# A change to a kernel

A Trainium2 kernel in raw Bass for eight cores. Each change is traced through the code before it is run; then its result is given, and at the end why.

## The inputs

From the reference program:

~~~python
kernel_name = 'mk_macaron_d1_jaxref_2048_f2dcb5'
~~~

The reference program's inputs, by name, type and shape, before any split over the cores:

~~~text
L0_attn_x: float32 [16, 2048, 2048]
L0_attn_q_kernel: float32 [2048, 2048]
L0_attn_k_kernel: float32 [2048, 512]
L0_attn_v_kernel: float32 [2048, 512]
L0_attn_out_kernel: float32 [2048, 2048]
L0_ffn_in_gamma: float32 [2048]
L0_ffn_in_beta: float32 [2048]
L0_ffn_agg_w: float32 [2048, 2048]
L0_ffn_agg_b: float32 [2048]
L0_ffn_pn_gamma: float32 [2048]
L0_ffn_pn_beta: float32 [2048]
L0_ffn_d1_w: float32 [2048, 8192]
L0_ffn_d1_b: float32 [8192]
L0_ffn_d2_w: float32 [8192, 2048]
L0_ffn_d2_b: float32 [2048]
L0_ffn_bc_w: float32 [2048, 2048]
L0_ffn_bc_b: float32 [2048]
L0_ffn_gate_w: float32 [2048, 2048]
L0_ffn_gate_b: float32 [2048]
L0_ffn_out_gamma: float32 [2048]
L0_ffn_out_beta: float32 [2048]
~~~

## The kernel

This version passes the check below. Parts that the changes do not touch are left out, as marked.

~~~python
import math
from contextlib import ExitStack
import numpy as np
import concourse.bass as bass
import concourse.mybir as mybir
from concourse.bass_utils import run_bass_kernel_spmd
F32 = mybir.dt.float32
BF16 = mybir.dt.bfloat16
AF = mybir.ActivationFunctionType
ALU = mybir.AluOpType
AX = mybir.AxisListType.X
TWO_PI = 2.0 * math.pi
TWO_PI_A = 6.28125
TWO_PI_B = float(np.float32(TWO_PI - TWO_PI_A))
TWO_PI_C = float(np.float32(TWO_PI - TWO_PI_A - TWO_PI_B))
PI_LO = float(np.nextafter(np.float32(math.pi), np.float32(0)))
ROUND = 12582912.0
INV_FREQ = (np.float32(1.0) / np.power(np.float32(10000.0), np.arange(0, 128, 2, dtype=np.float32)
                                       / np.float32(128))).astype(np.float32)
S, T, D, HF, HD, NH, NKV, KSTEPS = 2, 2048, 2048, 8192, 128, 16, 4, 4
G = NH // NKV
KT = D // 128
TT = T // 128
NT = S * TT
KVW = NKV * HD
EXP_SHIFT = 16.0
NB = NT // 4
NU = NB * NH
NJ = NU * 8
# ... lines 30 to 36 stand in the diff
RING = (6, 4)
GATE_FROM = 12
GATE_LAST = 112
KEPT = range(18, 32)
PART = len(KEPT) // 2
def block(L):
    if L < 8:
        return "agg", 0, L
    if L >= NBLK - 8:
        return "bc", 0, L - (NBLK - 8)
    ks, i = divmod(L - 8, 64)
    return ("d1", ks, i) if i < 32 else ("d2", ks, i - 32)
def cast_block(f, L):
    return f == 0 and L >= NBLK - 8
def kept(f, L):
    stage, ks, i = block(L)
    return KEPT.index(i) if f == 0 and stage == "d2" and ks and i in KEPT else None
def chain_steps():
    idle = [("idle",)] * 2
    def norm(key, turn):
        yield ("stats", key)
        yield from idle
        yield ("mean", key)
        yield ("dev", key)
        yield ("norm", key)
        if turn is not None:
            yield from idle
            yield ("turn", turn)
            yield ("copy", turn)
            yield from idle
    yield from norm("x", None)
    yield from norm("in", 0)
    for L in range(NBLK):
        stage, ks, i = block(L)
        if stage == "d1" and i == 0:
# ... lines 72 to 107 left out
    out, before = {}, {}
# ... lines 109 to 144 left out
def thought_uses():
    for f in range(2):
        turned = "TA"[f]
        for step in STEPS[f]:
            if step[0] == "lout":
                yield ("acc", f, "last"), "A", "v"
            elif step[0] == "mean":
                yield ("ls", f, step[1]), "A", "v"
            elif step[0] == "turn":
                yield ("tr", f, step[1]), turned, "v"
            elif step[0] == "turnh":
                yield ("h", f, step[1], step[2]), turned, "v"
            elif step[0] == "block":
# ... lines 158 to 160 left out
                elif stage != "d1" and i == 0:
# ... lines 162 to 165 left out
    filled, emptied, before, last, n = {}, {}, {}, {}, {"v": 0, "a": 0}
# ... lines 167 to 170 left out
        before[key] = last.get(bank)
# ... lines 172 to 174 left out
def gate_chunks():
    out, q, total = [], 0, NT * 4
    for L in range(NBLK):
        if L < GATE_FROM:
            upto = 0
        elif L < FIRST:
# ... lines 181 to 206 left out
def acc_done(J):
    u, j = divmod(J, 8)
    return u * 8 + max(j, 1)
def build_nc():
# ... lines 211 to 218 left out
    for name, shape in [
        ("qk", [D, NH * HD]), ("kk", [D, KVW]), ("vk", [D, KVW]), ("ok", [NH * HD, D]),
# ... lines 221 to 233 left out
    vd = dint("vd", [S, NKV, 128, TT, HD], BF16)
    sgd = dint("sgd", [S, T, D], BF16)
    gwv, qkv_, kkv, vkv, okv = (w[k].rearrange("(a p) n -> p a n", p=128)
                                for k in ("gw", "qk", "kk", "vk", "ok"))
    def rows_of(t, n):
        return t[n // TT, (n % TT) * 128:(n % TT) * 128 + 128, :]
# ... lines 240 to 249 left out
    with ExitStack() as st:
# ... lines 251 to 294 left out
        wbig = sb("wbig", [128, KT, D], BF16)
# ... lines 296 to 332 left out
        with ExitStack() as sc:
# ... lines 334 to 336 left out
            cosT = sb2("cosT", [128, TT, 64])
            sinT = sb2("sinT", [128, TT, 64])
            wkv = sb2("wkv", [128, KT, 2 * KVW], BF16)
# ... lines 340 to 346 left out
            vq = sb2("vq", [128, NKV, 4, HD], BF16)
# ... lines 348 to 352 left out
            with ExitStack() as sc2:
                def sb2t(n, s, d=F32):
                    return sc2.enter_context(nc.sbuf_tensor(n, s, d))
                ang, rnd, red, pos = (sb2t(n, [128, TT, 64])[:, :, :] for n in ("ang", "rnd", "red", "pos"))
            qk = sb2("qkb", [128, 2, D + KVW], BF16)
# ... lines 358 to 360 left out
        with ExitStack() as sc:
# ... lines 362 to 365 left out
            with ExitStack() as sc2:
                kr = sc2.enter_context(nc.sbuf_tensor("kr", [128, 2, T], BF16))
                vr = sc2.enter_context(nc.sbuf_tensor("vr", [128, 2, TT, HD], BF16))
# ... lines 369 to 399 left out
        d_wb = sem("d_wb")
# ... lines 401 to 403 left out
        d_gw = [sem(f"d_gw{i}") for i in range(4)]
# ... lines 405 to 437 left out
        d_wkv = sem("d_wkv")
# ... lines 439 to 443 left out
        d_vs = sem("d_vs")
# ... lines 445 to 456 left out
        a_pj = sem("a_pj")
# ... lines 458 to 513 left out
        def home(f, L):
# ... lines 515 to 518 left out
            if i < 8:
                return wbig[:, 2 * i:2 * i + 2, :]
# ... lines 521 to 535 left out
        def to_block(chain):
            while True:
                step = next(chain)
                if step[0] == "block":
                    stage, ks, i = block(step[1])
                    if stage == "d1" and i % 8 == 7:
                        next(chain)
                    return
        def tile_at(n):
            s, qb = BLOCKS[n // 4]
            return s * TT + qb * 4 + TILES[n % 4]
# ... lines 547 to 556 left out
        def prog_sync():
# ... lines 558 to 568 left out
            def thought(f):
# ... lines 570 to 597 left out
                def load_last_kv(g):
                    s, kv = divmod(g, NKV)
# ... lines 600 to 602 left out
                    e.dma_start(t["win"][:, g % 3, 1, :], vd[s, kv].rearrange("p i d -> p (i d)")).then_inc(
# ... lines 604 to 607 left out
                else:
                    for s in range(S):
                        e.dma_start(t["win"][:, 3, s, :], qd[s * TT + TT - 1].rearrange(
# ... lines 611 to 613 left out
                for step in STEPS[f]:
# ... lines 615 to 617 left out
                    elif step[0] == "lred":
# ... lines 619 to 621 left out
                    elif step == ("copy", 0):
                        e.wait_ge(v_tn, f * 6 + 1)
                        load_norm(f, ("png", "pnb"))
                    elif step[0] == "block":
                        if f == 0 and step[1] + 4 < FIRST:
                            load_units(step[1] + 4)
                        if f == 0 and 8 <= step[1] + 2 < FIRST:
                            store(step[1] + 2)
                        for L in LOADS_AT[f][step[1]]:
                            load(L)
                    yield step
            def store_sig(n):
                e.wait_ge(v_sg, n + 1)
                e.dma_start(rows_of(sgd, n), sg[:, n % 2, :]).then_inc(d_sg[n % 2], 16)
            def ffn1():
                e.wait_ge(g_zero, 2)
                load_last(0, x_in)
                load_norm(0, ("ing", "inb"))
                chain = thought(0)
                for L in range(NBLK):
                    to_block(chain)
                    for q in GATE[L]:
                        n, c = divmod(q, 4)
                        if c == 1 and n:
                            store_sig(n - 1)
                        if q == NT * 4 - 1:
                            store_sig(NT - 1)
                for i in range(2):
                    e.wait_ge(d_sg[i], 16 * (NT // 2))
            def proj():
                def load(n):
                    sl = n % 3
                    if n >= 3:
                        e.wait_ge(a_l1, n - 2)
                        e.wait_ge(d_x1[sl], 16 * (n // 3))
                    e.dma_start(x2t[:, sl, :], rows_of(x_in, n)).then_inc(d_xa[sl], 16)
                    if n >= 2:
                        e.wait_ge(v_x1, n - 1)
                    e.dma_start(sg2[:, n % 2, :], rows_of(sgd, n)).then_inc(d_sl[n % 2], 16)
                def store_x1(n):
                    e.wait_ge(v_x1, n + 1)
                    e.dma_start(rows_of(xs1, n), x2t[:, n % 3, :]).then_inc(d_x1[n % 3], 16)
                def store_qkv(m):
                    s, it = divmod(m, TT)
                    e.wait_ge(a_tr, TURNED["q1", m][1])
                    e.dma_start(qd[m], qT[:, :, :]).then_inc(d_qs, 16)
                    if m % 4 == 3:
                        e.wait_ge(a_tr, TURNED["k", m][1])
                        e.dma_start(kd[s, :, :, (it - 3) * 128:(it + 1) * 128].rearrange(
                            "k d t -> d k t"), kq[:, :, :]).then_inc(d_ks, 16)
                        e.wait_ge(a_pj, 6 * m + 6)
                        e.dma_start(vd[s, :, :, it - 3:it + 1, :].rearrange("k p i d -> p k (i d)"),
                                    vq[:, :, :, :].rearrange("p k i d -> p k (i d)")).then_inc(d_vs, 16)
                load(0)
                load(1)
                store_x1(0)
                load(2)
                store_x1(1)
                for n in range(NT + 1):
                    if n + 3 < NT:
                        load(n + 3)
                    if n + 2 < NT:
                        store_x1(n + 2)
                    if n:
                        store_qkv(n - 1)
                e.wait_ge(d_qs, 16 * NT)
                e.wait_ge(d_ks, 16 * (NT // 4))
                e.wait_ge(d_vs, 16 * (NT // 4))
                for i in range(3):
                    e.wait_ge(d_x1[i], 16 * len(range(i, NT, 3)))
            def attend():
                def load_group(g):
                    b, kv = divmod(g, NKV)
                    s, qb = BLOCKS[b]
                    n0 = s * TT + qb * 4
                    sl = g % 2
                    if g >= 2:
                        e.wait_ge(p_s, (g - 1) * 64)
                    e.dma_start(kr[:, sl, :], kd[s, kv]).then_inc(d_k[sl], 16)
                    e.dma_start(qr[:, sl, :, :, :].rearrange("d n h t -> d n (h t)"),
                                qd[n0:n0 + 4, :, kv * 4:kv * 4 + 4, :].rearrange(
                                    "n d h t -> d n (h t)")).then_inc(d_q[sl], 16)
                    if g >= 2:
                        e.wait_ge(p_pv, (g - 1) * 32)
                    e.dma_start(vr[:, sl, :, :], vd[s, kv]).then_inc(d_v[sl], 16)
                def load_x(n):
                    if n >= 2:
                        e.wait_ge(d_xo[n % 2], 16 * (n // 2))
                    e.dma_start(xa[:, n % 2, :], rows_of(xs1, tile_at(n))).then_inc(d_xr[n % 2], 16)
                def store_x(n):
                    e.wait_ge(v_op, 4 * n + 4)
                    e.dma_start(rows_of(xs2, tile_at(n)), xa[:, n % 2, :]).then_inc(d_xo[n % 2], 16)
                def load_piece(q):
                    c, t = divmod(q, 4)
                    if q == 8:
                        e.wait_ge(p_s, 2 * NJ)
                        e.wait_ge(p_pv, NJ)
                    elif q < 8 and q % 4 == 0:
# ... lines 720 to 732 stand in the diff
                        load_group(g + 1)
                    if i == 4 and g >= 5:
                        store_x(g - 5)
                        if g - 3 < NT - 4:
                            load_x(g - 3)
                    if J >= CHAIN_FROM:
                        next(chain, None)
                store_x(NT - 5)
                for _ in chain:
                    pass
                arrive(e)
                for q in range(16):
                    load_piece(q)
            def last_out_and_ffn2():
                def store_piece(q):
                    c, t = divmod(q, 4)
                    e.wait_ge(v_op, 4 * (NT - 4) + q + 1)
                    e.dma_start(rows_of(xs2, tile_at(NT - 4 + t))[:, c * 512:(c + 1) * 512], piece(q)).then_inc(
                        d_to, 16)
                def load(n):
                    sl = n % 6
                    if n == 3:
                        e.wait_ge(d_to, 256)
                    if n >= 6:
                        e.wait_ge(d_y[sl], 16 * (n // 6))
                    e.dma_start(x4[sl], rows_of(xs2, n)).then_inc(d_x4[sl], 16)
                def store(n):
                    e.wait_ge(v_y, n + 1)
                    e.dma_start(rows_of(y_out, n), x4[n % 6]).then_inc(d_y[n % 6], 16)
                for n in range(3):
                    load(n)
                for q in range(16):
                    store_piece(q)
                for n in range(NT + 3):
# ... lines 767 to 779 left out
        def prog_pool():
# ... lines 781 to 791 left out
            for i, c in enumerate((HD / D, 1.0 / KVW, HD * 1e-6, 1e-6)):
# ... lines 793 to 811 left out
            def thought(f):
                t = spaces[f]
                def load(L):
                    if not cast_block(f, L):
                        return
                    slot, ld, val = win_sem(f, L)
                    wait_slot(e, f, L)
                    e.dma_start(home(f, L), block_fp32(L)).then_inc(ld, 16)
                i = 0
                for step in STEPS[f]:
                    if step[0] == "dev":
                        i += 1
                        e.wait_ge(v_ve, f * 6 + i)
                        e.tensor_tensor(t["tq"][:, 2:3], t["tq"][:, 1:2], pw[:, 0:1],
                                        ALU.pow).then_inc(g_tr, 1)
                    elif step[0] == "block":
                        for L in LOADS_AT[f][step[1]]:
                            load(L)
                    yield step
            def load_out(g, b):
                e.dma_start(g[:, :], w["outg"][None, :].broadcast_to([128, D])).then_inc(d_out, 16)
                e.dma_start(b[:, :], w["outb"][None, :].broadcast_to([128, D])).then_inc(d_out, 16)
            def gate_ln(n):
                e.wait_ge(v_st, n + 1)
                if n:
                    e.wait_ge(g_ln, n)
                rsqrt(mv[:, n % 2, 1:2], mv[:, n % 2, 0:1], sA[:, n, 0:1], sA[:, n, 1:2], 1e-5, g_ln)
            def ffn1():
                zero_consts(0)
                chain = thought(0)
                e.dma_start(gbrow[:, :], w["gb"][None, :]).then_inc(d_gb, 16)
                load_out(gOB1, bOB1)
                for L in range(NBLK):
                    to_block(chain)
                    if L == 0:
                        for c in range(4):
                            e.dma_start(wbig[:, :, c * 512:(c + 1) * 512],
                                        gwv[:, :, c * 512:(c + 1) * 512]).then_inc(d_gw[c], 16)
                    if L == GATE_FROM:
                        gate_ln(0)
                        gate_ln(1)
                    for q in GATE[L]:
                        n, c = divmod(q, 4)
# ... lines 855 to 861 stand in the diff
                for j in range(64):
                    e.memset(freq[:, j:j + 1], float(INV_FREQ[j])).then_inc(g_tab, 1)
                e.iota(pos, pattern=[[128, TT], [0, 64]], base=0, channel_multiplier=1,
                       allow_small_or_imprecise_dtypes=True).then_inc(g_tab, 1)
                def copy_outer(i):
                    m, q = divmod(i, 4)
                    rows = slice(q * 512, (q + 1) * 512)
                    e.dma_start(outer[m, rows, :], w["bcw" if m else "aggw"][rows, :]).then_inc(d_outer, 16)
                def ln_out(n):
                    sl = n % 2
                    e.wait_ge(v_u2, n + 1)
                    if n:
                        e.wait_ge(g_l1, n)
                    if n >= 2:
                        e.wait_ge(a_v, n - 1)
                    rsqrt(mv2[:, sl, 1:2], mv2[:, sl, 0:1], lnr2[:, sl, 0:1], lnr2[:, sl, 1:2], 1e-6, g_l2)
                def ln_att(n):
                    sl = n % 2
                    e.wait_ge(v_s1, n + 1)
                    e.wait_ge(g_l2, n + 1)
                    if n >= 2:
                        e.wait_ge(a_l1, n - 1)
                    rsqrt(mv[:, sl, 1:2], mv[:, sl, 0:1], lnr[:, sl, 0:1], lnr[:, sl, 1:2], 1e-5, g_l1)
                ln_out(0)
                ln_att(0)
                ln_out(1)
                ln_att(1)
                ln_out(2)
                for n in range(NT):
                    sl = n % 2
                    if n + 2 < NT:
                        ln_att(n + 2)
                    if n + 3 < NT:
                        ln_out(n + 3)
# ... lines 896 to 906 left out
            def ffn2_last():
# ... lines 908 to 918 left out
                for c in range(4):
# ... lines 920 to 923 left out
                    e.dma_start(wbig[:, :, c * 512:(c + 1) * 512],
# ... lines 925 to 935 left out
            e.dma_start(wbig[:, :, :], okv[:, :, :]).then_inc(d_wb, 16)
            chain = thought(1)
            for J in range(CHAIN_FROM, NJ):
                next(chain, None)
            for _ in chain:
# ... lines 941 to 945 left out
        def prog_act():
# ... lines 947 to 950 left out
            def thought(f):
                t = spaces[f]
                if f == 0:
                    cast(0)
                    cast(1)
                for step in STEPS[f]:
                    if f == 0 and step[0] == "block" and step[1] + 2 < FIRST:
                        cast(step[1] + 2)
                    if step[0] == "lscore":
                        g = step[1]
                        e.wait_ge(p_lscore, g + 1)
                        e.activation(t["hb"][:, g * 64:g * 64 + 64], banks[f][0][:, (g % 2) * 64:(g % 2) * 64 + 64],
                                     AF.Exp, bias=-EXP_SHIFT, scale=1.0).then_inc(a_lexp, 1)
                    elif step[0] == "gelu":
                        _, ks, cb = step
                        e.wait_ge(p_u, PU["d1", f, ks, cb])
                        if (ks, cb) != (0, 0):
                            e.wait_ge(p_u, PU["h", f, ks - (cb == 0), (cb - 1) % 4])
                        e.activation(t["hb"][:, :], banks[f][0][:, :], AF.Gelu).then_inc(a_u, 1)
                    yield step
# ... lines 971 to 981 left out
                if n + 2 < NT:
                    load_x(n + 2)
            def ffn1():
                load_x(0)
                load_x(1)
                chain = thought(0)
                for L in range(NBLK):
                    to_block(chain)
                    if L == GATE_FROM:
                        normalise(0)
                    for q in GATE[L]:
                        n, c = divmod(q, 4)
                        if c == 0 and n + 1 < NT:
                            normalise(n + 1)
                        e.wait_ge(p_g, q + 1)
                        if c == 0 and n >= 2:
                            e.wait_ge(d_sg[n % 2], 16 * (n // 2))
                        e.activation(sg[:, n % 2, c * 512:(c + 1) * 512], pg[q % 4][:, :], AF.Tanh,
                                     scale=0.5).then_inc(a_th, 1)
            def proj():
                def out_norm(n):
                    sl = n % 2
                    e.wait_ge(g_l2, n + 1)
                    e.activation(sg2[:, sl, :], uu[:, :], AF.Identity, bias=lnr2[:, sl, 1:2],
                                 scale=lnr2[:, sl, 0:1]).then_inc(a_v, 1)
                def att_norm(n):
                    sl = n % 2
                    e.wait_ge(g_l1, n + 1)
                    if n:
                        e.wait_ge(p_trq, TRQ["x1", n - 1])
                    if n >= 2:
                        e.wait_ge(a_ss, 2 * n - 2)
                    e.activation(xn2[:, :], x2t[:, n % 3, :], AF.Identity, bias=lnr[:, sl, 1:2],
                                 scale=lnr[:, sl, 0:1]).then_inc(a_l1, 1)
# ... lines 1016 to 1022 stand in the diff
                    b = pt[(TRQ[key] - 1) % 4]
                    e.activation(dst, b[:, 0:width * 128].rearrange("p (a b) -> p a b", b=128),
                                 AF.Identity).then_inc(a_tr, 1)
                def empty_qk(m):
                    if m:
                        e.wait_ge(d_qs, 16 * m)
                    for h in range(2):
                        empty(("q%d" % h, m), qT[:, h * 8:h * 8 + 8, :], 8)
                    if m >= 4 and m % 4 == 0:
                        e.wait_ge(d_ks, 16 * (m // 4))
                    empty(("k", m), kq[:, :, (m % 4) * 128:(m % 4) * 128 + 128], 4)
                out_norm(0)
                att_norm(0)
                out_norm(1)
                out_norm(2)
                e.wait_ge(v_sin, 1)
                e.activation(sinT[:, :, :], red, AF.Sin).then_inc(a_tab, 1)
                e.wait_ge(v_cos, 1)
                e.activation(cosT[:, :, :], ang, AF.Sin).then_inc(a_tab, 1)
                e.wait_ge(a_tab, 2)
                for n in range(NT + 1):
                    sl = n % 2
                    if n < NT:
                        if n >= 2:
                            e.wait_ge(p_trq, TRQ["k", n - 2])
                        take(n, 0)
                        if n + 1 < NT:
                            att_norm(n + 1)
                        take(n, 1)
                        take(n, 2)
                        take(n, 3)
                        take(n, 4)
                        e.wait_ge(a_pj, n * 6 + 5)
                        if n >= 2:
                            e.wait_ge(g_rms, n - 1)
                        if n:
                            e.wait_ge(a_ss, 2 * n)
                        e.wait_ge(p_trq, TRQ["x1", min(n + 1, NT - 1)])
                        e.activation(xn2[:, :], qk[:, sl, 0:D], AF.Square,
                                     accum_out=ssq[:, sl, 0:1]).then_inc(a_ss, 1)
# ... lines 1063 to 1070 stand in the diff
                        c = n * 6 + 5
                        e.wait_ge(p_pj, c + 1)
                        if n >= 4 and n % 4 == 0:
# ... lines 1074 to 1079 stand in the diff
                    if u:
                        e.wait_ge(a_rc, u)
                        e.wait_ge(v_enc, u)
                    e.activation(rc[:, :], pM[u % 2][:, :], AF.Ln).then_inc(a_ls, 1)
                    e.wait_ge(a_ls, u + 1)
                    e.activation(rc[:, :], rc[:, :], AF.Exp, scale=-1.0).then_inc(a_rc, 1)
                chain = thought(1)
                for J in range(NJ):
                    for i in range(2):
                        kt = 2 * J + i
                        e.wait_ge(p_s, kt + 1)
                        if J >= 4 and i == 0:
                            e.wait_ge(p_pv, J - 3)
                            e.wait_ge(v_acc, acc_done(J - 4))
                        e.activation(pP[:, J % 4, i * 512:(i + 1) * 512], pS[kt % 3][:, :], AF.Exp,
                                     bias=-EXP_SHIFT, scale=1.0).then_inc(a_ex, 1)
                    if J % 8 == 5 and J >= 8:
                        invert(J // 8 - 1)
                    if J >= CHAIN_FROM:
                        next(chain, None)
                invert(NU - 1)
                for _ in chain:
                    pass
            def ffn2_last():
                def normalise(n):
                    e.wait_ge(g_ln4, n + 1)
                    if n >= 2:
                        e.wait_ge(p_x4, 2 * (n - 1))
                    e.activation(xn4[:, n % 2, :], x4[n % 6], AF.Identity, bias=sA[:, n, 1:2],
                                 scale=sA[:, n, 0:1]).then_inc(a_ln4, 1)
                def out_norm(n):
                    e.wait_ge(g_l4, n + 1)
                    e.activation(sg4[n % 4], u4[:, n % 2, :], AF.Identity, bias=lnr2[:, n % 2, 1:2],
                                 scale=lnr2[:, n % 2, 0:1]).then_inc(a_v4, 1)
                normalise(0)
# ... lines 1115 to 1138 left out
        def prog_dve():
# ... lines 1140 to 1161 left out
            def spread(f, dst):
                for i in range(8):
                    s, j = divmod(i, 4)
# ... lines 1165 to 1174 left out
            def thought(f):
# ... lines 1176 to 1194 left out
                for step in STEPS[f]:
# ... lines 1196 to 1198 left out
                    if kind == "lred":
                        seq(e.memset(t["tfm"][:, :, :, :], 0.0))
                        e.wait_ge(a_lexp, 2 * NKV)
                        e.tensor_reduce(ta[:, 0:32].rearrange("p (g h) -> p g h", h=4),
                                        t["hb"][:, :].rearrange("p (g i h) -> p g h i", i=TT, h=4), AX,
# ... lines 1204 to 1206 left out
                    elif kind == "lquot":
# ... lines 1208 to 1213 left out
                    elif kind == "ladd":
                        e.wait_ge(d_con, 160 * f + 96)
                        add_up(("acc", f, "last"))
                    elif kind == "stats":
                        if key == "x":
                            e.wait_ge(d_con, 160 * f + 96)
                        elif key != "in":
# ... lines 1221 to 1225 left out
                    elif kind == "dev":
# ... lines 1227 to 1232 left out
                    elif kind == "norm":
# ... lines 1234 to 1242 left out
                    elif kind == "copy":
# ... lines 1244 to 1246 left out
                    elif kind == "copyh":
# ... lines 1248 to 1251 left out
                    elif kind == "last":
                        add_up(("acc", f, KSTEPS - 1))
                        e.tensor_copy(t["tnb"][:, :], th).then_inc(v_tn, 1)
                    elif kind == "out":
# ... lines 1256 to 1263 left out
            def ffn1():
                build_sel(0)
                build_bsel(bsel1)
                chain = thought(0)
# ... lines 1268 to 1283 left out
                for L in range(NBLK):
                    to_block(chain)
# ... lines 1286 to 1289 left out
                    for q in GATE[L]:
                        n, c = divmod(q, 4)
# ... lines 1292 to 1301 left out
                for _ in chain:
# ... lines 1303 to 1305 left out
            def tables():
                e.wait_ge(g_tab, 65)
                fb = freq[:, :].unsqueeze(1).broadcast_to([128, TT, 64])
# ... lines 1309 to 1321 left out
            def proj():
                def mix(n):
                    sl = n % 2
                    e.wait_ge(d_sl[sl], 16 * (n // 2 + 1))
                    seq(e.tensor_tensor(sg2[:, sl, :], sg2[:, sl, :], bcB1[:, n // TT, :], ALU.mult))
# ... lines 1327 to 1352 left out
                def rope(n, i):
                    sl, it = n % 2, n % TT
                    src = qk[:, sl, 0:D] if i == 0 else qk[:, sl, D:D + KVW]
# ... lines 1356 to 1360 left out
                    e.tensor_scalar(cosR[:, i, 0:64], cosT[:, it, :], r, None, ALU.mult)
                    e.tensor_scalar(cosR[:, i, 64:128], cosT[:, it, :], r, None, ALU.mult)
                    e.tensor_scalar(sinR[:, i, 0:64], sinT[:, it, :], r, -1.0, ALU.mult, ALU.mult)
                    seq(e.tensor_scalar(sinR[:, i, 64:128], sinT[:, it, :], r, None, ALU.mult))
# ... lines 1365 to 1395 left out
            def project_out(i):
                n, c = divmod(i, 4)
# ... lines 1398 to 1408 left out
            def attend():
                build_sel(1)
                chain = thought(1)
                def add_pair(J):
                    u, j = divmod(J, 8)
# ... lines 1414 to 1429 left out
                def normalise(u):
                    b, h = divmod(u, NH)
# ... lines 1432 to 1437 left out
                for u in range(NU + 1):
                    for j in range(8):
# ... lines 1440 to 1445 left out
                        if u < NU and u * 8 + j >= CHAIN_FROM:
                            next(chain, None)
                for _ in chain:
                    pass
            def ffn2_last():
# ... lines 1451 to 1462 left out
                def mix(n):
# ... lines 1464 to 1466 left out
                    seq(e.tensor_tensor(sg4[sl], sg4[sl], bcB4[:, n // TT, :], ALU.mult))
# ... lines 1468 to 1479 left out
                for i in range(16):
# ... lines 1481 to 1484 left out
                    elif 2 <= i < 10:
                        next(rows)
                    elif i == 10:
                        next(rows, None)
                        in_stats(0)
                    elif i == 11:
                        in_stats(1)
                    elif i == 12:
                        halve_out(1, gOB4, bOB4)
                    elif i == 14:
# ... lines 1495 to 1512 left out
        def prog_pe():
            e = nc.tensor
            def thought(f):
                t = spaces[f]
                acc_bank, turn_bank = banks[f]
                ls = tn = 0
                def turn(key, src):
                    wait_emptied(e, BEFORE[key])
                    for i in range(4):
                        q = e.transpose(turn_bank[:, i * 128:(i + 1) * 128], src[:, i * 128:(i + 1) * 128],
                                        ident[:, :])
                    q.then_inc(p_u, 1)
                e.wait_ge(v_sel, f + 1)
                for step in STEPS[f]:
                    kind, key = step[0], step[1] if len(step) > 1 else None
                    if kind == "lscore":
                        s, kv = divmod(key, NKV)
                        if key == 0:
                            e.wait_ge(d_lq, 32)
                        else:
                            e.wait_ge(a_lexp, key)
                        e.wait_ge(d_lkv[key % 3], 32 * (key // 3 + 1))
                        ql = t["win"][:, 3, s, :].rearrange("d (h t) -> d h t", t=128)
                        for i in range(TT):
                            c = (key % 2) * 64 + i * 4
                            q = e.matmul(acc_bank[:, c:c + 4], t["win"][:, key % 3, 0, i * 128:(i + 1) * 128],
                                         ql[:, kv * 4:kv * 4 + 4, 127], start=True, stop=True)
                        q.then_inc(p_lscore, 1)
                    elif kind == "lvalue":
                        e.wait_ge(a_lexp, key + 1)
                        for i in range(TT):
                            c = key * 64 + i * 4
                            q = e.matmul(acc_bank[:, 128 + key * 4:132 + key * 4],
                                         t["win"][:, key % 3, 1, i * 128:(i + 1) * 128], t["hb"][:, c:c + 4],
                                         start=(i == 0), stop=(i == TT - 1))
                        q.then_inc(p_lval, 1)
                    elif kind == "lsum":
                        e.wait_ge(v_last, 2)
                        e.matmul(acc_bank[:, 192:224], ones1[:, :], t["tnb"][:, 0:32], start=True,
# ... lines 1552 to 1558 stand in the diff
                                q = e.matmul(acc_bank[32 * j:32 * j + 32, :], enc[:, h, :],
                                             wbig[:, h, j * 512:(j + 1) * 512], start=(h == 0),
                                             stop=(h == NH - 1), tile_position=(0, 32 * j))
                        q.then_inc(p_u, 1)
                    elif kind == "mean":
                        ls += 1
                        e.wait_ge(v_ls, f * 6 + ls)
                        wait_emptied(e, BEFORE["ls", f, key])
                        e.matmul(acc_bank[:, 0:2], t["avg"][:, :], t["tmv"][:, :], start=True,
                                 stop=True).then_inc(p_u, 1)
                    elif kind == "turn":
                        tn += 1
                        e.wait_ge(v_tn, f * 6 + tn)
                        turn(("tr", f, key), t["tnb"])
                    elif kind == "turnh":
                        _, ks, cb = step
                        e.wait_ge(a_u, EMPTIED["d1", f, ks, cb][1])
                        turn(("h", f, ks, cb), t["hb"])
                    elif kind == "block":
                        L = step[1]
                        stage, ks, i = block(L)
                        per = {"d1": 8, "d2": 32, "agg": 8, "bc": 8}[stage]
                        use = (("d1", f, ks, i // 8) if stage == "d1" else
                               ("acc", f, ks if stage == "d2" else stage))
                        if i % per == 0:
                            wait_emptied(e, BEFORE[use])
                            if stage == "d2":
                                e.wait_ge(v_u, EMPTIED["h", f, ks, 3][1])
                            elif stage != "d1" or i == 0:
                                e.wait_ge(v_u, EMPTIED["tr", f, {"agg": 0, "d1": ks + 1, "bc": 5}[stage]][1])
                        if (f, L) in WIN:
                            slot, ld, val = win_sem(f, L)
                            e.wait_ge(ld, val)
                        elif ks == 1 and kept(f, L) is not None and kept(f, L) % PART == 0:
                            e.wait_ge(d_kept[kept(f, L) // PART], 16 * PART)
                        rows = home(f, L)
                        for a in range(2):
                            if f == 0 and L < FIRST:
                                e.wait_ge((v_cast, a_cast)[a], L + 1)
                            kt = (i % per) * 2 + a
                            if stage == "d2":
                                lhs = t["t2fm"][:, kt // 16, kt % 4, (kt // 4) % 4, :]
                            else:
                                lhs = t["tfm"][:, kt % 4, kt // 4, :]
                            for j in range(4):
                                q = e.matmul(acc_bank[32 * j:32 * j + 32, :], lhs,
                                             rows[:, a, j * 512:(j + 1) * 512],
                                             start=(kt == 0), stop=False, tile_position=(0, 32 * j))
# ... lines 1607 to 1617 left out
            def spread(f, bsel):
                e.wait_ge(v_bsel, f + 1)
                e.wait_ge(v_u, EMPTIED["acc", f, "bc"][1])
                for i in range(8):
                    s, j = divmod(i, 4)
# ... lines 1623 to 1626 left out
            def gate(pg, xfm, gbrow, n, c, p_done, a_emptied):
# ... lines 1628 to 1630 left out
                for kt in range(KT):
                    e.matmul(pg[q % 4][:, :], xfm[:, n % 2, kt, :], wbig[:, kt, c * 512:(c + 1) * 512],
                             start=(kt == 0), stop=False)
                e.matmul(pg[q % 4][:, :], ones1[0:1, :], gbrow[0:1, c * 512:(c + 1) * 512], start=False,
                         stop=True).then_inc(p_done, 1)
            def ffn1():
                chain = thought(0)
# ... lines 1638 to 1647 left out
                for L in range(NBLK):
                    to_block(chain)
                    if L == GATE_FROM:
                        turn_x(0)
                        e.wait_ge(d_gb, 16)
                    for q in GATE[L]:
                        n, c = divmod(q, 4)
                        if n == 0:
                            e.wait_ge(d_gw[c], 16)
                        if c == 0:
                            e.wait_ge(v_x, 2 * n + 2)
                        gate(pg, xfm, gbrow, n, c, p_g, a_th)
                        if c == 1 and n + 1 < NT:
                            turn_x(n + 1)
                for _ in chain:
                    pass
                for _ in spread(0, bsel1):
                    pass
            def proj():
                def turn(key, src, width):
                    i = TRQ[key] - 1
                    if i >= 4:
                        by, val = TURNED[TURNS[i - 4]]
                        e.wait_ge(v_tr if by == "v" else a_tr, val)
                    for j in range(width):
                        q = e.transpose(pt[i % 4][:, j * 128:(j + 1) * 128], src[:, j * 128:(j + 1) * 128],
                                        ident[:, :])
                    q.then_inc(p_trq, 1)
                def turn_x(n):
                    e.wait_ge(a_l1, n + 1)
                    for h in range(2):
                        turn(("x%d" % h, n), xn2[:, h * 1024:(h + 1) * 1024], 8)
                def turn_qk(n):
                    e.wait_ge(v_rope, n + 1)
                    for h in range(2):
                        turn(("q%d" % h, n), qk[:, n % 2, h * 1024:(h + 1) * 1024], 8)
                    turn(("k", n), qk[:, n % 2, D:D + KVW], 4)
                def chunk(n, i):
# ... lines 1686 to 1704 stand in the diff
                        chunk(n, i)
                    if n + 1 < NT:
# ... lines 1707 to 1715 stand in the diff
                c, t = divmod(r, 4) if b == NB - 1 else (r % 4, r // 4)
                t = TILES[t]
# ... lines 1718 to 1724 stand in the diff
                    e.wait_ge(a_rc, min(i + 15, NU))
                for kk in (2 * j, 2 * j + 1):
                    q = e.matmul(pM[i % 2][:, :], encT[:, b % 2, kk, t * 128:(t + 1) * 128],
                                 wbig[:, kk, c * 512:(c + 1) * 512], start=(kk == 0), stop=(kk == NH - 1))
                if j == 7:
                    q.then_inc(p_op, 1)
            def attend():
                def scores(kt):
                    u, i = divmod(kt, TT)
                    g, h = divmod(u, 4)
                    sl = g % 2
                    if i == 0 and h == 0:
                        e.wait_ge(d_k[sl], 16 * (g // 2 + 1))
                        e.wait_ge(d_q[sl], 16 * (g // 2 + 1))
                    if kt >= 3:
                        e.wait_ge(a_ex, kt - 2)
                    e.matmul(pS[kt % 3][:, :], kr[:, sl, i * 128:(i + 1) * 128], qr[:, sl, :, h, :],
                             start=True, stop=True).then_inc(p_s, 1)
                def values(J):
                    u, j = divmod(J, 8)
                    g, h = divmod(u, 4)
                    sl = g % 2
                    if j == 0 and h == 0:
                        e.wait_ge(d_v[sl], 16 * (g // 2 + 1))
                    if j == 0 and u >= 2:
                        e.wait_ge(v_enc, u - 1)
                    e.wait_ge(a_ex, 2 * J + 2)
                    for i in range(2):
                        kt = 2 * j + i
                        q = e.matmul(pO[u % 2][:, :], vr[:, sl, kt, :], pP[:, J % 4, i * 512:(i + 1) * 512],
                                     start=(kt == 0), stop=(kt == TT - 1))
                    q.then_inc(p_pv, 1)
                def key_sum(u):
                    e.wait_ge(v_acc, (u + 1) * 8)
# ... lines 1759 to 1764 left out
                chain = thought(1)
                for J in range(NJ):
                    u, j = divmod(J, 8)
# ... lines 1768 to 1775 left out
                    if J >= CHAIN_FROM:
                        next(chain, None)
# ... lines 1778 to 1780 left out
                for _ in chain:
                    pass
            def ffn2_last():
# ... lines 1784 to 1794 left out
                for i in range(16):
# ... lines 1796 to 1799 left out
                    elif 2 <= i < 10:
                        next(rows)
                    elif i == 14:
# ... lines 1803 to 1851 left out
~~~

## The check

Each version is built for the chip and then run in the instruction-level simulator with its race detector on. The run must end, and the outputs must be finite and agree with the reference within bounds. A version can fail by a data race, a semaphore race, a deadlock, NaN or inf, wrong values, a read of memory that it has not written, or a refusal by the build. The simulator fills memory that was never written with NaN and refuses most reads of bytes that still belong to an earlier tile. The race detector takes semaphore waits and drains, with what follows from them, as order. Queue order serves between TensorE's matmuls and transposes, except in the row-tile case below; on another engine it does not order a compute instruction's write after an earlier compute instruction's read, whatever the distance. It also counts as data races, when nothing orders them, two engines on one PSUM bank and 32-partition quadrant, reads included; two matmuls from different row tiles of one tiling mode into one bank and quadrant; and two Pool instructions in which different Q7 cores both read or both write the same 16 partitions, the cores being counted from each operand's start partition. A wait on an engine's compute instruction covers its earlier compute instructions. Most reads of SBUF or PSUM bytes last written under another tensor's name are refused, padding included.

## Change 1, to the kernel above

~~~diff
--- before.py
+++ after.py
@@ -30,7 +30,7 @@
 LAG = 2
 BLOCKS = ((0, 3), (1, 3), (0, 0), (0, 1), (0, 2), (1, 0), (1, 1), (1, 2))
 TILES = (3, 0, 1, 2)
-CHAIN_FROM = 16
+CHAIN_FROM = 48
 NBLK = 8 + KSTEPS * 64 + 8
 FIRST = 72
 NW = (4, 4)
@@ -720,13 +720,14 @@
                         e.wait_ge(d_xo[q // 4], 16 * ((NT - 4) // 2))
                     e.dma_start(piece(q), rows_of(xs1, tile_at(NT - 4 + t))[:, c * 512:(c + 1) * 512]).then_inc(
                         d_tr[c], 16)
+                load_group(0)
+                chain = thought(1)
+                next(chain)
                 e.wait_ge(g_zero, 4)
                 load_last(1, xs1)
                 load_norm(1, ("ing", "inb"))
-                load_group(0)
                 load_x(0)
                 load_x(1)
-                chain = thought(1)
                 for J in range(NJ):
                     g, i = divmod(J, 32)
                     if i == 0 and g + 1 < NB * NKV:
@@ -855,7 +856,9 @@
                         if c == 0 and n + 2 < NT:
                             gate_ln(n + 2)
                 e.wait_ge(p_win, 8 + 64 * (KSTEPS - 1) + 32 + KEPT[7] + 1)
-                e.dma_start(wbig[:, :, :], qkv_[:, :, :]).then_inc(d_wb, 16)
+                for c in range(4):
+                    e.dma_start(wbig[:, :, c * 512:(c + 1) * 512],
+                                qkv_[:, :, c * 512:(c + 1) * 512]).then_inc(d_gw[c], 16)
             def proj():
                 e.dma_start(wkv[:, :, 0:KVW], kkv[:, :, :]).then_inc(d_wkv, 16)
                 e.dma_start(wkv[:, :, KVW:2 * KVW], vkv[:, :, :]).then_inc(d_wkv, 16)
@@ -1016,7 +1019,7 @@
                 def take(n, i):
                     c = n * 6 + i
                     e.wait_ge(p_pj, c + 1)
-                    col = D if i == 0 else (i - 1) * 512
+                    col = i * 512
                     e.activation(qk[:, n % 2, col:col + 512], pj[c % 4][:, :], AF.Identity).then_inc(a_pj, 1)
                 def empty(key, dst, width):
                     e.wait_ge(p_trq, TRQ[key])
@@ -1063,8 +1066,6 @@
                         e.wait_ge(a_ss, 2 * n + 1)
                         e.activation(xn2[:, 0:KVW], qk[:, sl, D:D + KVW], AF.Square,
                                      accum_out=ssq[:, sl, 1:2]).then_inc(a_ss, 1)
-                    if n:
-                        empty_qk(n - 1)
                     if n + 3 < NT:
                         out_norm(n + 3)
                     if n < NT:
@@ -1074,6 +1075,8 @@
                             e.wait_ge(d_vs, 16 * (n // 4))
                         e.activation(vq[:, :, n % 4, :], pj[c % 4][:, :].rearrange("p (k d) -> p k d", d=HD),
                                      AF.Identity).then_inc(a_pj, 1)
+                    if n:
+                        empty_qk(n - 1)
             def attend():
                 def invert(u):
                     e.wait_ge(p_sum, u + 1)
@@ -1552,7 +1555,7 @@
                                  stop=True).then_inc(p_lval, 1)
                     elif kind == "lout":
                         e.wait_ge(v_last, 4)
-                        e.wait_ge(d_wb, 32)
+                        e.wait_ge(d_wb, 16)
                         enc = t["tfm"][:, :, :, :].rearrange("p a b c -> p (a b) c")
                         for h in range(NH):
                             for j in range(4):
@@ -1686,19 +1689,19 @@
                     c = n * 6 + i
                     if c >= 4:
                         e.wait_ge(a_pj, c - 3)
+                    if n == 0 and i < 4:
+                        e.wait_ge(d_gw[i], 32)
+                    elif n == 0 and i == 4:
+                        e.wait_ge(d_wkv, 32)
                     for kt in range(KT):
-                        if i == 0:
-                            wt = wkv[:, kt, 0:KVW]
-                        elif i == 5:
-                            wt = wkv[:, kt, KVW:2 * KVW]
+                        if i < 4:
+                            wt = wbig[:, kt, i * 512:(i + 1) * 512]
                         else:
-                            wt = wbig[:, kt, (i - 1) * 512:i * 512]
+                            wt = wkv[:, kt, (i - 4) * KVW:(i - 3) * KVW]
                         q = e.matmul(pj[c % 4][:, :], xf2[:, n % 2, kt, :], wt, start=(kt == 0),
                                      stop=(kt == KT - 1))
                     q.then_inc(p_pj, 1)
                 turn_x(0)
-                e.wait_ge(d_wkv, 32)
-                e.wait_ge(d_wb, 16)
                 for n in range(NT):
                     e.wait_ge(v_tr, TURNED["x1", n][1])
                     for i in range(3):
@@ -1707,9 +1710,9 @@
                         turn_x(n + 1)
                     chunk(n, 3)
                     chunk(n, 4)
+                    chunk(n, 5)
                     if n:
                         turn_qk(n - 1)
-                    chunk(n, 5)
                 turn_qk(NT - 1)
             def project_out(i, j):
                 b, r = divmod(i, 16)
@@ -1718,7 +1721,7 @@
                 if r == 0:
                     e.wait_ge(v_enc, b * 16 + 2 * j + 2)
                 if j == 0 and i == 0:
-                    e.wait_ge(d_wb, 32)
+                    e.wait_ge(d_wb, 16)
                 if j == 0 and i >= 2:
                     e.wait_ge(v_op, i - 1)
                 if j == 0:
~~~

### Trace

1. Hunks in order.
 - `CHAIN_FROM` 16 to 48: when every engine begins stepping `thought(1)` in attend.
 - sync `attend`: `load_group(0)`, `chain = thought(1)` and one `next(chain)` now precede the `g_zero` wait, `load_last` and `load_norm`.
 - Pool end of `ffn1`: the q weights go into `wbig` in four column pieces, `d_gw[c]` += 16 each, instead of one DMA on `d_wb`.
 - ACT `take`: column `i*512`.
 - ACT proj loop: `empty_qk(n - 1)` moves behind the V copy of tile n.
 - PE `lout` and `project_out`: `d_wb` 32 becomes 16.
 - PE `chunk`: order q0..q3, K, V, with waits on `d_gw[i]` 32 and `d_wkv` 32; the two waits before the loop go.
 - PE proj loop: `chunk(n, 5)` before `turn_qk(n - 1)`.

2. `CHAIN_FROM`. NB = 32/4 = 8, NU = 128, NJ = 1024. Each printed engine loop starts stepping at `CHAIN_FROM`, by a `>= CHAIN_FROM` test or, on Pool, by `range(CHAIN_FROM, NJ)`, and each drains the rest with `for _ in chain`. Starting at 48 leaves 976 slots. All users take the same constant, so the engines stay aligned.

3. Sync prologue. `next(chain)` issues the last-token loads of `qd`, `kd` and `vd` into `win`, and runs sync one step ahead. Could that read `qd` before it is written? Sync itself ended proj with `e.wait_ge(d_qs, 16 * NT)`, and likewise `d_ks` and `d_vs`, so those DRAM bytes have landed. Whether the `g_zero` wait also guarded bytes of `win` lies in lines left out (zero_consts, the allocations); no finding.

4. `d_gw` counts. First gw load: 16 per semaphore at L = 0. PE's gate waits for 16 at n = 0. Can the second increment meet that wait? Pool issues the second set after `p_win` >= 8 + 192 + 32 + 25 + 1 = 258. `GATE_LAST` is 112, so PE passed those waits well before block 257. The second set gives 32, which `chunk(0, i)` asks for, i = 0..3. The same `p_win` wait covers the kept blocks 0..7 that `home` puts in `wbig`; KEPT[7] = 25 is the last of them at ks = 3. It guarded the old single DMA in the same place.

5. `d_wb` now has one printed increment, from the `okv` load, so 16 is its full count, and both waiters (`lout`, `project_out`) ask for 16. The Pool wait that holds the `okv` load behind the last read of `wbig` is in left-out lines. The last read moves earlier, from chunk 4 to chunk 3, so a `p_pj` count that covered chunk 4 covers it too.

6. Column mapping. i = 0..3: `wbig[:, kt, i*512:...]` to `qk` columns 0, 512, 1024, 1536. i = 4: `wkv[:, kt, 0:512]` to column 2048 = D, the K part. i = 5: `wkv` 512:1024, which the V copy takes as c = 6n + 5. The q Square waits `a_pj` >= 6n + 5, so takes 0..4 are in. The values stay consistent.

7. PE banks. `chunk` needs `a_pj` >= c - 3. chunk(n,5) needs 6n + 2+1-1 = 6n + 2, which is take(n,1). No dependence on `empty_qk`. The order of the transposes among themselves is unchanged (x of n+1, then q0, q1, k of n-1), so `TRQ` and the `i - 4` bank rule hold. x1(n+1) needs q0(n-2) emptied, which ACT does at the end of its trip n-1, before trip n.

8. The moved `empty_qk`, run on ACT. What does the V copy, which now stands ahead of it, wait for? The lines are `e.wait_ge(p_pj, c + 1)`, then `if n >= 4 and n % 4 == 0:` with `e.wait_ge(d_vs, 16 * (n // 4))`, then the write of `vq[:, :, n % 4, :]`.
 - Trip 0: no `empty_qk`. Trip 1: V copy, then `empty_qk(0)`. It raises `a_tr` for q0, q1, k of 0.
 - Trips 2 and 3: V copy, then `empty_qk(1)`, `empty_qk(2)`. No `d_vs` wait.
 - Trip 4: `out_norm(7)`, then the V copy waits for `d_vs` >= 16. `empty_qk(3)` comes after it on the same queue.

9. Who gives the first 16 on `d_vs`? Only `store_qkv(m)` with `m % 4 == 3`, so m = 3 on sync. That function begins with `e.wait_ge(a_tr, TURNED["q1", m][1])`, then waits `TURNED["k", m]`, then `a_pj` >= 24, then issues the `vd` store. The first two counts for m = 3 come from `empty(("q1", 3), ...)` and `empty(("k", 3), ...)`, that is, from `empty_qk(3)`.

10. Could another instruction supply `a_tr` or `d_vs`? `a_tr` rises in `empty`, whose printed callers are the three in `empty_qk`. `TURNED["q1", 3]` names the count after q1 of tile 3; after trip 3 ACT has emptied only tiles 0 to 2 (9 of them), while q1 of tile 3 is the 11th. `d_vs` has one printed increment. So ACT's V copy of tile 4 waits for sync's `vd` store; sync waits for `a_tr` from `empty_qk(3)`; that stands behind the V copy on ACT. The Trainium skill states ScalarE's queue is strict FIFO, so ACT cannot step over the blocked copy.

11. Does the old order contain the same cycle? There `empty_qk(3)` ran in trip 4 before the V copy, so sync could pass and store. The move alone makes the cycle.

12. PE side at that point: chunk(4,5) and `turn_qk(3)` can be issued; then chunk(5,3), c = 33, needs `a_pj` >= 30, which is the blocked copy of V(4). It stalls there at the latest. No engine breaks the cycle.

13. Weighing. The weight pieces, counts and columns close by the printed lines. The attend prologue comes later than proj and is never reached. The cycle at tile 4 of proj arises on every schedule, after ffn1 has run with its order otherwise kept. The forecast is a deadlock: ACT holds at `d_vs` >= 16 and sync at `a_tr` for q1 of tile 3.

Verdict before the run: it deadlocks (chance of passing: 2 in 100).

### Result

The version deadlocked.

~~~text
DeadlockException: Deadlock detected!
simulate(): machine quiescent with 5 timeline(s) still parked — deadlock:
  Core 0: ACT waits for SP, SP waits for ACT.
  Core 0: ACT is stuck at I-5307 (EventSemaphore, just before kernel.py:1076): d_vs (Sem178) is 0 and must be >= 16. SP I-1140 (DMACopy, kernel.py:673) would add 16, but comes 5 instructions after I-1135, where SP is stuck; 7 more instructions would add to it.
  Core 0: SP is stuck at I-1135 (EventSemaphore, just before kernel.py:667): a_tr (Sem195) is 9 and must be >= 11. ACT I-5311 (Activation, kernel.py:1027) would add 1, but comes 4 instructions after I-5307, where ACT is stuck; 86 more instructions would add to it.
  Core 0: DVE is stuck at I-14985 (EventSemaphore, just before kernel.py:1354): p_trq (Sem196) is 24 and must be >= 25. PE I-28043 (Matmult, kernel.py:1676) would add 1, but comes 9 instructions after I-28034, where PE is stuck; 135 more instructions would add to it.
  Core 0: PE is stuck at I-28034 (EventSemaphore, just before kernel.py:1676): a_l1 (Sem190) is 6 and must be >= 7. ACT I-5322 (Activation, kernel.py:1017) would add 1, but comes 15 instructions after I-5307, where ACT is stuck; 25 more instructions would add to it.
  Core 0: PL is stuck at I-3039 (EventSemaphore, just before kernel.py:809): v_u2 (Sem184) is 8 and must be >= 9. DVE I-15002 (BNStatsAggregate, kernel.py:1266) would add 1, but comes 17 instructions after I-14985, where DVE is stuck; 23 more instructions would add to it.
~~~

## Trying a fix

Steps 8 to 10 found it: `d_vs` 0 of 16 parks ACT, and `a_tr` 9 of 11 parks SP. The `vd` store reads only `vq`, covered by `a_pj` >= 24, so issuing it before the `a_tr` waits breaks the cycle and keeps the V copy first.

~~~diff
--- before.py
+++ after.py
@@ -664,4 +664,8 @@
                 def store_qkv(m):
                     s, it = divmod(m, TT)
+                    if m % 4 == 3:
+                        e.wait_ge(a_pj, 6 * m + 6)
+                        e.dma_start(vd[s, :, :, it - 3:it + 1, :].rearrange("k p i d -> p k (i d)"),
+                                    vq[:, :, :, :].rearrange("p k i d -> p k (i d)")).then_inc(d_vs, 16)
                     e.wait_ge(a_tr, TURNED["q1", m][1])
                     e.dma_start(qd[m], qT[:, :, :]).then_inc(d_qs, 16)
@@ -670,7 +674,4 @@
                         e.dma_start(kd[s, :, :, (it - 3) * 128:(it + 1) * 128].rearrange(
                             "k d t -> d k t"), kq[:, :, :]).then_inc(d_ks, 16)
-                        e.wait_ge(a_pj, 6 * m + 6)
-                        e.dma_start(vd[s, :, :, it - 3:it + 1, :].rearrange("k p i d -> p k (i d)"),
-                                    vq[:, :, :, :].rearrange("p k i d -> p k (i d)")).then_inc(d_vs, 16)
                 load(0)
                 load(1)
~~~

SP had already reached `store_qkv(3)` when it parked, and the V copy of tile 3 precedes that of tile 4 on ACT, so `a_pj` >= 24 holds and `d_vs` reaches 16. Tiles 8, 12 and so on repeat the pattern. Semaphore totals and buffers stay the same. The remaining risk is a fault first reached in attend, where the early `next(chain)` loads and left-out users of `d_gw` could race. A pass is likely. Chance of passing: 85 in 100.

The patched version passed the check.

The run confirms the reordered `store_qkv`; the patched version was not run on a chip. The patch cures the cycle and keeps the whole change. It adds no order: in ACT's queue the V copy of tile m already precedes `empty_qk(m)`. ACT could be mended instead, with `empty_qk(n - 1)` ahead of the V copy where `n % 4 == 0`, which gives up the new order in those trips; that form was not run. The attend hunks were not tested alone.

## Why change 1 failed

The deciding rule comes from the code: two in-order streams deadlock when each waits for a count that the other issues later. Before the change `empty_qk(n - 1)` stood ahead of the `d_vs` wait, so sync could pass its `a_tr` waits and store V. A chip would hang too: the Trainium skill gives ScalarE a strict FIFO and names unsatisfiable waits as a cause of hangs.

The trace in hindsight. Steps 8 to 10 decided it: they put the `d_vs` wait ahead of `empty_qk(3)` and counted the turns as the message does. Step 12's stall "at the latest" at `chunk(5,3)` holds; the message has PE stopping a little earlier, at `a_l1` >= 7, which is `turn_x(6)`, with `p_trq` at 24 (12 x turns and 12 of tiles 0 to 3).

Steps 3, 4 and 5 rested partly on left-out lines: the guard on `win`, the placement of kept blocks, and the Pool wait before the `okv` load. The failing run stopped before attend, so it says nothing of the first and the last; the patched version, which keeps these edits, passed the check.

To carry over. When a consumer step is moved behind a wait on one engine, list what the stream that raises that semaphore waits for before its increment, and check that none of it is now issued behind the same wait. Run it at the first trip where the wait is active, here tile 4.
